# Causal masking of the row-maximum scores in the steady phases: cell-wise mask rows added to the stacked operands, with 32×32 mask products on the diagonal

A Trainium2 kernel in raw Bass, reviewed for correctness before it was run.

## The reference

~~~python
import numpy as np
import jax
import jax.numpy as jnp
def _softmax(x, axis=-1):
    return jax.nn.softmax(x, axis=axis)
def _gelu(x):
    return jax.nn.gelu(x, approximate=True)
def _silu(x):
    return jax.nn.silu(x)
def _sigmoid(x):
    return jax.nn.sigmoid(x)
def _layernorm(x, axis=-1, eps=1e-05):
    m = jnp.mean(x, axis=axis, keepdims=True)
    v = jnp.var(x, axis=axis, keepdims=True)
    return (x - m) / jnp.sqrt(v + eps)
def _scatter_add(tgt, idx, src, axis=0):
    return tgt.at[idx].add(src)
def _segment_sum(src, seg, n):
    return jax.ops.segment_sum(src, seg, n)
kernel_name = 'mk_decoder_preln_d1_seqx_r8_3f6fa4'
def setup_inputs(seed: int=0):
    np.random.seed(seed)
    _w = jnp.asarray
    def _rec_inputs():
        import jax
        import jax.numpy as jnp
        _rk = jax.random.key(seed)
        x = 0.0002417 + 0.9998 * jax.random.normal(jax.random.fold_in(_rk, 1), (16, 256, 128), jnp.float32)
        _lenS = 256 - jax.random.randint(jax.random.fold_in(_rk, 7), (16,), 0, max(1, 256 // 4) + 1, jnp.int32)
        _lenS2 = 64 - jax.random.randint(jax.random.fold_in(_rk, 8), (16,), 0, max(1, 64 // 4) + 1, jnp.int32)
        _ctx_1024P = jax.random.normal(jax.random.fold_in(_rk, 11), (16, 16, 128), jnp.float32)
        _ctx_1024c = jax.random.dirichlet(jax.random.fold_in(_rk, 511), 0.3 * jnp.ones((16,), jnp.float32), (16, 64))
        _ctx_1024t = jnp.einsum('bsk,bkd->bsd', _ctx_1024c, _ctx_1024P)
        _ctx_1024t = _ctx_1024t * jax.lax.rsqrt(jnp.mean(jnp.square(_ctx_1024t)) + 1e-12) * 0.953939
        ctx_1024 = 7.22013e-05 + 1.00017 * (_ctx_1024t + 0.3 * jax.random.normal(jax.random.fold_in(_rk, 611), (16, 64, 128), jnp.float32))
        return (x, ctx_1024)
    x, ctx_1024 = _rec_inputs()
    def _L0_attn_setup():
        import jax, jax.numpy as jnp
        import numpy as np
        NUM_HEADS = 16
        LN_EPS = 1e-05
        key = jax.random.key(seed)
        ks = jax.random.split(key, 5)
        B, S, E = (4, 128, 128)
        x = jax.random.normal(ks[0], (B, S, E), dtype=jnp.float32)
        Wq = jax.random.normal(ks[1], (E, E), dtype=jnp.float32) * E ** (-0.5)
        Wk = jax.random.normal(ks[2], (E, E), dtype=jnp.float32) * E ** (-0.5)
        Wv = jax.random.normal(ks[3], (E, E), dtype=jnp.float32) * E ** (-0.5)
        Wo = jax.random.normal(ks[4], (E, E), dtype=jnp.float32) * E ** (-0.5)
        gamma = jnp.ones((E,), dtype=jnp.float32)
        beta = jnp.zeros((E,), dtype=jnp.float32)
        return {'x': x, 'Wq': Wq, 'Wk': Wk, 'Wv': Wv, 'Wo': Wo, 'gamma': gamma, 'beta': beta}
    _L0_attn_all = _L0_attn_setup()
    _L0_attn_in = {k: v for k, v in _L0_attn_all.items() if k in ('Wq', 'Wk', 'Wv', 'Wo', 'gamma', 'beta')}
    del _L0_attn_all
    def _L0_xattn_setup():
        import jax, jax.numpy as jnp
        import numpy as np
        D_MODEL = 128
        B, S = (4, 256)
        key = jax.random.key(seed)
        ks = jax.random.split(key, 10)
        s = 1.0 / np.sqrt(D_MODEL)
        return {'k': jax.random.normal(ks[0], (B, S, D_MODEL), jnp.float32), 'v': jax.random.normal(ks[1], (B, S, D_MODEL), jnp.float32), 'q': jax.random.normal(ks[2], (B, S, D_MODEL), jnp.float32), 'Wk': jax.random.normal(ks[3], (D_MODEL, D_MODEL), jnp.float32) * s, 'Wv': jax.random.normal(ks[4], (D_MODEL, D_MODEL), jnp.float32) * s, 'bv': jnp.zeros((D_MODEL,), jnp.float32), 'Wq': jax.random.normal(ks[5], (D_MODEL, D_MODEL), jnp.float32) * s, 'bq': jnp.zeros((D_MODEL,), jnp.float32), 'Wo': jax.random.normal(ks[6], (D_MODEL, D_MODEL), jnp.float32) * s, 'bo': jnp.zeros((D_MODEL,), jnp.float32)}
    _L0_xattn_all = _L0_xattn_setup()
    _L0_xattn_in = {k: v for k, v in _L0_xattn_all.items() if k in ('Wk', 'Wv', 'bv', 'Wq', 'bq', 'Wo', 'bo')}
    del _L0_xattn_all
    def _L0_ffn_setup():
        import jax, jax.numpy as jnp
        import numpy as np
        ALPHA = 1.5
        TEMP = 1.0
        N_ITER = 25
        THRESH = 1e-09
        def entmax_bisect(X, alpha=ALPHA, n_iter=N_ITER):
            d = X.shape[-1]
            inv_am1 = 1.0 / (alpha - 1.0)
            Xs = X * (alpha - 1.0)
            max_val = jnp.max(Xs, axis=-1, keepdims=True)
            tau_lo = max_val - 1.0
            tau_hi = max_val - (1.0 / d) ** (alpha - 1.0)
            f_lo = jnp.sum(jnp.maximum(Xs - tau_lo, 0.0) ** inv_am1, axis=-1, keepdims=True) - 1.0
            def body(i, carry):
                tau_lo, dm, _ = carry
                dm = dm * 0.5
                tau_m = tau_lo + dm
                f_m = jnp.sum(jnp.maximum(Xs - tau_m, 0.0) ** inv_am1, axis=-1, keepdims=True) - 1.0
                tau_lo = jnp.where(f_m * f_lo >= 0.0, tau_m, tau_lo)
                return (tau_lo, dm, tau_m)
            dm0 = tau_hi - tau_lo
            _, _, tau_m = jax.lax.fori_loop(0, n_iter, body, (tau_lo, dm0, tau_lo))
            p = jnp.maximum(Xs - tau_m, 0.0) ** inv_am1
            return p / jnp.sum(p, axis=-1, keepdims=True)
        key = jax.random.key(seed)
        ks = jax.random.split(key, 8)
        B, S, D, E = (2, 128, 128, 8)
        F = 4 * D
        return {'x': jax.random.normal(ks[0], (B, S, D), jnp.float32), 'Wr': jax.random.normal(ks[1], (D, E), jnp.float32) * 0.02, 'br': jnp.zeros((E,), jnp.float32), 'W1': jax.random.normal(ks[2], (E, D, F), jnp.float32) * 0.02, 'b1': jnp.zeros((E, F), jnp.float32), 'W2': jax.random.normal(ks[3], (E, F, D), jnp.float32) * 0.02, 'b2': jnp.zeros((E, D), jnp.float32)}
    _L0_ffn_all = _L0_ffn_setup()
    _L0_ffn_in = {k: v for k, v in _L0_ffn_all.items() if k in ('Wr', 'br', 'W1', 'b1', 'W2', 'b2')}
    del _L0_ffn_all
    return {'x': x, 'ctx_1024': ctx_1024, 'L0_attn_Wq': _L0_attn_in['Wq'], 'L0_attn_Wk': _L0_attn_in['Wk'], 'L0_attn_Wv': _L0_attn_in['Wv'], 'L0_attn_Wo': _L0_attn_in['Wo'], 'L0_attn_gamma': _L0_attn_in['gamma'], 'L0_attn_beta': _L0_attn_in['beta'], 'L0_xattn_Wk': _L0_xattn_in['Wk'], 'L0_xattn_Wv': _L0_xattn_in['Wv'], 'L0_xattn_bv': _L0_xattn_in['bv'], 'L0_xattn_Wq': _L0_xattn_in['Wq'], 'L0_xattn_bq': _L0_xattn_in['bq'], 'L0_xattn_Wo': _L0_xattn_in['Wo'], 'L0_xattn_bo': _L0_xattn_in['bo'], 'L0_ffn_Wr': _L0_ffn_in['Wr'], 'L0_ffn_br': _L0_ffn_in['br'], 'L0_ffn_W1': _L0_ffn_in['W1'], 'L0_ffn_b1': _L0_ffn_in['b1'], 'L0_ffn_W2': _L0_ffn_in['W2'], 'L0_ffn_b2': _L0_ffn_in['b2']}
def reference(x, ctx_1024, L0_attn_Wq, L0_attn_Wk, L0_attn_Wv, L0_attn_Wo, L0_attn_gamma, L0_attn_beta, L0_xattn_Wk, L0_xattn_Wv, L0_xattn_bv, L0_xattn_Wq, L0_xattn_bq, L0_xattn_Wo, L0_xattn_bo, L0_ffn_Wr, L0_ffn_br, L0_ffn_W1, L0_ffn_b1, L0_ffn_W2, L0_ffn_b2):
    import jax
    import jax.numpy as jnp
    def _L0_attn_ref(x, Wq, Wk, Wv, Wo, gamma, beta):
        import jax, jax.numpy as jnp
        import numpy as np
        NUM_HEADS = 16
        LN_EPS = 1e-05
        B, S, E = x.shape
        H = NUM_HEADS
        D = E // H
        scale = 1.0 / D ** 0.5
        q = x @ Wq.T
        k = x @ Wk.T * scale
        v = x @ Wv.T
        qh = q.reshape(B, S, H, D)
        kh = k.reshape(B, S, H, D)
        qk = jnp.einsum('bthd,bshd->bhts', qh, kh)
        causal = jnp.tril(jnp.ones((S, S), dtype=bool))
        qk = jnp.where(causal, qk, -jnp.inf)
        attn = jax.nn.softmax(qk, axis=-1)
        vh = v.reshape(B, S, D, H)
        qkv = jnp.einsum('bsdh,bhts->bthd', vh, attn)
        qkv = qkv.reshape(B, S, E)
        mu = jnp.mean(qkv, axis=-1, keepdims=True)
        var = jnp.mean(jnp.square(qkv - mu), axis=-1, keepdims=True)
        ln = (qkv - mu) * jax.lax.rsqrt(var + LN_EPS) * gamma + beta
        return ln @ Wo.T
    def _L0_xattn_ref(k, v, q, Wk, Wv, bv, Wq, bq, Wo, bo):
        import jax, jax.numpy as jnp
        import numpy as np
        D_MODEL = 128
        B, S = (4, 256)
        kp = jnp.einsum('bsd,ed->bse', k, Wk)
        vp = jnp.einsum('bsd,ed->bse', v, Wv) + bv
        qp = jnp.einsum('bsd,ed->bse', q, Wq) + bq
        scale = 1.0 / jnp.sqrt(jnp.float32(kp.shape[-1]))
        scores = jnp.einsum('bqd,bkd->bqk', qp, kp) * scale
        probs = jax.nn.softmax(scores, axis=-1)
        ctx = jnp.einsum('bqk,bkd->bqd', probs, vp)
        return jnp.einsum('bqd,ed->bqe', ctx, Wo) + bo
    def _L0_ffn_ref(x, Wr, br, W1, b1, W2, b2):
        import jax, jax.numpy as jnp
        import numpy as np
        ALPHA = 1.5
        TEMP = 1.0
        N_ITER = 25
        THRESH = 1e-09
        def entmax_bisect(X, alpha=ALPHA, n_iter=N_ITER):
            d = X.shape[-1]
            inv_am1 = 1.0 / (alpha - 1.0)
            Xs = X * (alpha - 1.0)
            max_val = jnp.max(Xs, axis=-1, keepdims=True)
            tau_lo = max_val - 1.0
            tau_hi = max_val - (1.0 / d) ** (alpha - 1.0)
            f_lo = jnp.sum(jnp.maximum(Xs - tau_lo, 0.0) ** inv_am1, axis=-1, keepdims=True) - 1.0
            def body(i, carry):
                tau_lo, dm, _ = carry
                dm = dm * 0.5
                tau_m = tau_lo + dm
                f_m = jnp.sum(jnp.maximum(Xs - tau_m, 0.0) ** inv_am1, axis=-1, keepdims=True) - 1.0
                tau_lo = jnp.where(f_m * f_lo >= 0.0, tau_m, tau_lo)
                return (tau_lo, dm, tau_m)
            dm0 = tau_hi - tau_lo
            _, _, tau_m = jax.lax.fori_loop(0, n_iter, body, (tau_lo, dm0, tau_lo))
            p = jnp.maximum(Xs - tau_m, 0.0) ** inv_am1
            return p / jnp.sum(p, axis=-1, keepdims=True)
        B, S, D = x.shape
        xt = x.reshape(B * S, D)
        logits = (xt @ Wr + br) / TEMP
        gates = entmax_bisect(logits)
        gates = jnp.where(gates > THRESH, gates, 0.0)
        h = jax.nn.relu(jnp.einsum('td,edf->etf', xt, W1) + b1[:, None, :])
        y = jnp.einsum('etf,efd->etd', h, W2) + b2[:, None, :]
        out = jnp.einsum('etd,te->td', y, gates)
        return out.reshape(B, S, D)
    x = x + _L0_attn_ref(_layernorm(x, axis=-1), L0_attn_Wq, L0_attn_Wk, L0_attn_Wv, L0_attn_Wo, L0_attn_gamma, L0_attn_beta)
    x = x + _L0_xattn_ref(ctx_1024, ctx_1024, _layernorm(x, axis=-1), L0_xattn_Wk, L0_xattn_Wv, L0_xattn_bv, L0_xattn_Wq, L0_xattn_bq, L0_xattn_Wo, L0_xattn_bo)
    x = x + _L0_ffn_ref(_layernorm(x, axis=-1), L0_ffn_Wr, L0_ffn_br, L0_ffn_W1, L0_ffn_b1, L0_ffn_W2, L0_ffn_b2)
    return x
_drawn_inputs = setup_inputs
def setup_inputs(seed=0):
    import zlib
    import numpy as np
    out = dict(_drawn_inputs(seed))
    spreads = {'L0_attn_gamma': (1.0, 0.2),
     'L0_attn_beta': (0.0, 0.1),
     'L0_xattn_bv': (0.0, 0.1),
     'L0_xattn_bq': (0.0, 0.445),
     'L0_xattn_bo': (0.0, 0.1),
     'L0_ffn_br': (0.0, 0.676),
     'L0_ffn_b1': (0.0, 0.8),
     'L0_ffn_b2': (0.0, 0.326)}
    factors = {'L0_ffn_Wr': 3.372, 'L0_ffn_W1': 3.408, 'L0_ffn_W2': 2.718}
    for name, (base, spread) in spreads.items():
        noise = np.random.default_rng([zlib.crc32(name.encode()), seed]).standard_normal(out[name].shape)
        drawn = base * np.exp(spread * noise) if base else spread * noise
        out[name] = jnp.asarray(drawn.astype(out[name].dtype))
    for name, factor in factors.items():
        out[name] = (out[name] * factor).astype(out[name].dtype)
    return out
~~~

## The kernel before

This version passed the check below.

Parts that the change does not touch are left out, as marked.

~~~python
import concourse.bass as bass
from concourse import mybir
from contextlib import ExitStack
from typing import NamedTuple
F32 = mybir.dt.float32
F32R = mybir.dt.float32r
BF16 = mybir.dt.bfloat16
ALU = mybir.AluOpType
ACT = mybir.ActivationFunctionType
AX = mybir.AxisListType
P = 128
B, S, E = 16, 256, 128
C = 64
H, D = 16, 8
NE, F = 8, 512
FB = F // P
TOK = 2 * S
NT = TOK // P
NP = B * S // TOK
NG, NJ = 4, 4
ROWS = 4 * D
VW = 32
LN_EPS = 1e-5
K_SCALE = float(D) ** -0.5
C_SCALE = float(E) ** -0.5
MASKED = -1e30
YB = 3
CHUNKS = NE * FB
HB = 3
EARLY = 4
LAG = 2
SLOTS = CHUNKS + LAG + 16
# ... lines 33 to 41 left out
Z_STEPS = [
# ... lines 43 to 68 left out
A_STEPS = [
# ... lines 70 to 108 left out
X_STEPS = [
# ... lines 110 to 125 left out
G_STEPS = [
    Step("YT", 0, "m", pe=13.51, dve=13.01, sp=0.5),
]
FIRST = [
# ... lines 130 to 132 left out
    Step("masks", 0, "-", pool=0.25),
    Step("xwv", 0, "t", pe=0.25, act=0.5, dve=1.75),
    Step("constants", 0, "-", pool=0.5),
    Step("Q", 0, "u", pe=0.5, act=0.75, dve=0.5),
    Step("K", 0, "y", pe=0.75, act=1, dve=0.75, sp=0.25),
    Step("xwk", 0, "v", pe=1, act=1.25, dve=1.5),
    Step("SZ", 1, "-", dve=1, pool=0.75),
    Step("V", 0, "s", pe=1.25, dve=1.25),
    Step("cT", 0, "m", pe=1.5, act=1.5, dve=2),
    Step("wr", 0, "y", pe=1.75, act=2, dve=3.5),
    Step("kp", 0, "u", pe=2, act=1.75, dve=3.75),
    Step("MAX", 0, "s", pe=2.25, dve=2.25),
    Step("w1r", 0, "-", act=2.25, pool=1),
    Step("MAX", 1, "t", pe=2.5, dve=2.5),
    Step("w1r", 1, "-", act=2.5, pool=1.25),
    Step("MAX", 2, "s", pe=2.75, dve=2.75),
    Step("w1r", 2, "-", act=2.75, pool=1.5),
    Step("MAX", 3, "t", pe=3, dve=3),
    Step("w1r", 3, "-", act=3, pool=1.75),
    Step("MAX", 4, "s", pe=3.25, dve=3.25),
    Step("pairs", 0, "-", act=3.5, dve=5.5),
    Step("MAX", 5, "t", pe=3.5, dve=4),
    Step("MAX", 6, "s", pe=3.75, dve=4.25),
    Step("MAX", 7, "t", pe=4, dve=4.5),
    Step("MAX", 8, "s", pe=4.25, dve=4.75),
# ... lines 158 to 269 left out
TABLES = ("wo", "gwo", "xwk", "xwv", "xwo", "bias", "wr", "cT", "kp", "vp", "ka", "vo", "w1")
BY_HI = ("xwk", "xwv", "xwo", "wr", "cT", "kp", "vp", "ka", "vo", "w1")
FILL = {("MAX", 0): 2, ("MAX", 1): 2, ("MAX", 2): 2, ("MAX", 5): 2, ("MAX", 6): 2, ("MAX", 9): 3, ("MAX", 13): 3, ("MAX", 14): 1, ("MAX", 16): 5, ("MAX", 19): 4, ("MAX", 22): 3, ("MAX", 23): 4, ("MT", 0): 1, ("MT", 1): 1, ("MT", 3): 4, ("PT", 1): 1, ("PV", 1): 1, ("PV", 3): 1, ("PV", 6): 2, ("PV", 7): 1, ("SC", 0): 1, ("SC", 2): 5, ("SC", 4): 3, ("SC", 5): 1, ("SC", 8): 1, ("SC", 11): 2, ("SC", 16): 2, ("SC", 17): 2, ("SC", 18): 2, ("SC", 19): 5, ("T1", 0): 2, ("T2", 0): 2, ("T2", 1): 2, ("T3", 0): 1, ("XO", 1): 1, ("bias", 0): 1, ("cT", 0): 5, ("gwo", 0): 5, ("kp", 0): 3, ("vp", 0): 2, ("w1", 0): 2, ("w1", 6): 2, ("w1", 7): 1, ("xwk", 0): 3, ("xwv", 0): 4}
PER = {"T1": 1, "Q": 1, "K": 1, "V": 1, "MAX": 12, "MT": 2, "SC": 16}
BUFFERS = "stmuvy"
NO_BUFFER = "-"
class Phase:
    KINDS = [("W", "A", "Z"), ("X", "A", "Z"), ("X", "A", "Z", "G"), ("X", "A", "G"), ("X", "G"), ("G",)]
    LOOP, ROUNDS = 2, NP - 3
    def __init__(self, kind, g=None, f=None, a=None, z=None):
        self.g, self.f, self.a, self.z = g, f, a, z
        self.parts = self.KINDS[kind]
# ... lines 282 to 300 left out
    def in_order(self, engine):
        place = Step._fields.index(engine)
        return sorted([s for s in self.all if s[place] is not None], key=lambda s: s[place])
    def fill(self, step):
        return self.before[step.buf] + self.order[step.buf].index(step[0:2])
    def find(self, name, n=0):
# ... lines 307 to 313 left out
    def chain(self, h):
        return "ab"[h]
    def steps(self, engine, slot, late=None):
        place = Step._fields.index(engine)
        return [s for s in self.in_order(engine)
# ... lines 319 to 327 left out
def bass_decoder_layer(nc, x, ctx_in, wq, wk, wv, wo, gamma, beta, xwk, xwv, xbv, xwq, xbq, xwo, xbo,
# ... lines 329 to 333 left out
    with ctx:
        def sb(name, shape, dt=F32):
            return ctx.enter_context(nc.sbuf_tensor(name, shape, dt))
        def ps(name, shape):
            return ctx.enter_context(nc.psum_tensor(name, shape, F32))
        def sem(name):
            return ctx.enter_context(nc.semaphore(name))
# ... lines 341 to 378 left out
        q_hi, q_lo, k_hi, k_lo = (qk[:, n, :] for n in range(4))
        stacks = sb("stacks", [P, 2, NG, TOK], F32R)
        qs, ks = stacks[:, 0], stacks[:, 1]
        v_t = sb("v_t", [P, NT, H, VW])
        negmax = sb("negmax", [P, NT, H])
        nm_hi, nm_lo = q_hi[0:H, :], q_lo[0:H, :]
        prob = sb("prob", [P, 2, NJ, 3 * P])
        attT = sb("attT", [P, 2, NG, S])
        rden = sb("rden", [P, NT, H])
        att = sb("att", [P, NT, E])
# ... lines 389 to 400 left out
        w_in = sums[:, :, :, :].rearrange("p a k e -> p (a k) e")
        fT_hi = sb("fT_hi", [P, TOK], F32R)
        fT_lo = sb("fT_lo", [P, TOK], F32R)
        xT_hi, xT_lo = ({n: w[:, k * P:(k + 1) * P] for k, n in enumerate(("xwk", "xwv", "xwo"))}
                        for w in (fT_hi, fT_lo))
        h_hi = sb("h_hi", [P, HB, TOK], F32R)
        h_lo = sb("h_lo", [P, HB, TOK], F32R)
        with nc.sbuf_tensor("uT", [P, 2, TOK], F32R) as uT:
            uT_hi, uT_lo = uT[:, 0, :], uT[:, 1, :]
        y_sb = sb("y_sb", [P, YB, TOK])
        br_row = x1[0:1, 2, E // 2:E // 2 + NE]
        acc = sb("acc", [P, TOK])
        gate_b = sb("gate_b", [P, NE, TOK])
        stage = gate_b
        c_in = prob[:, 0, :, :].rearrange("p j t -> p (j t)")[:, 0:NP * E].rearrange("p (n e) -> p n e", e=E)
        b1_pairs = w2_lo[:, CHUNKS - 8:CHUNKS, :].rearrange("p c e -> p (c e)")
        xbo_pair, centre_r, share_r, ones_r = (w2_hi[:, CHUNKS - 4 + k, :] for k in range(4))
        whole = prob[:, 1, :, :].rearrange("p j t -> p (j t)")[:, 0:2 * F + E]
        (cT_hi, kp_hi, vp_hi), (cT_lo, kp_lo, vp_lo) = ([w[:, k, :] for k in range(3)] for w in (h_hi, h_lo))
        xs = sb("xs", [P, NT, NE])
        lmax = sb("lmax", [P, NT])
        below = sb("below", [P, NT, NE])
        over = sb("over", [P, NT * NE, NE])
        excess = sb("excess", [P, NT, NE])
        moments = sb("moments", [P, 3, NT, NE])
# ... lines 426 to 436 left out
        gate = sb("gate", [P, NT, NE])
        sbuf_s = ps("sbuf_s", [P, NJ, TOK])
        sbuf_m = ps("sbuf_m", [P, TOK])
        h_ps = ps("h_ps", [P, 2, TOK])
        y_ps = ps("y_ps", [P, TOK])
        ps_of = {"s": sbuf_s[:, 0, :], "t": sbuf_s[:, 2, :], "m": sbuf_m[:, :],
                 "u": h_ps[:, 0, :], "v": h_ps[:, 1, :], "y": y_ps[:, :]}
        halves = {"s": sbuf_s[:, 0:2, :], "t": sbuf_s[:, 2:4, :]}
        x_loaded = sem("x_loaded")
        xr_loaded = sem("xr_loaded")
# ... lines 447 to 469 left out
        dve_step = sem("dve_step")
        pool_step = sem("pool_step")
        full = {b: sem(f"full_{b}") for b in BUFFERS}
        free = {b: sem(f"free_{b}") for b in BUFFERS}
        var_made = {k: sem(f"var_made_{k}") for k in "zab"}
        vareps_made = {k: sem(f"vareps_made_{k}") for k in "zab"}
        rstd_made = {k: sem(f"rstd_made_{k}") for k in "zab"}
        normed = {k: sem(f"normed_{k}") for k in "zab"}
        hi_made = {k: sem(f"hi_made_{k}") for k in "zab"}
        stacked = sem("stacked")
        nm_stacked = [sem(f"nm_stacked_{b}") for b in range(2)]
        nm_cleared = sem("nm_cleared")
        pool_turn = sem("pool_turn")
        sp_turn = sem("sp_turn")
        prob_made = sem("prob_made")
        cmax_made = {k: sem(f"cmax_made_{k}") for k in "ab"}
        h_full = sem("h_full")
        hhi_made = sem("hhi_made")
        hlo_made = sem("hlo_made")
        second_done = sem("second_done")
        excess_made = sem("excess_made")
        y_made = sem("y_made")
        summed = sem("summed")
        g_spread = [sem(f"g_spread_{k}") for k in range(NE // 2)]
        kept_made = sem("kept_made")
# ... lines 495 to 499 left out
        def filled(eng, ph, step):
            eng.wait_ge(full[step.buf], ph.fill(step) + 1)
        def drained(eng, ph, name, n=0):
            step = ph.find(name, n)
            eng.wait_ge(free[step.buf], ph.fill(step) + 1)
        def words(ap):
            return ap.bitcast(F32)
        def pair_of_heads(n):
            return prob[:, n // 2 % 2, 2 * (n % 2):2 * (n % 2) + 2, :]
        def blocks(ap, first):
            b = ap.rearrange("p (c t) -> p c t", t=P)
            return b[:, 0:3:2, :] if first else b[:, 1, :]
        def stack_order(ap):
            return ap.rearrange("p (k g) -> p g k", g=NG)
        def as_w2(ap):
            return ap.rearrange("p n f -> p (n f)").rearrange("p (c d) -> p c d", d=E)
        SPLIT = {"T1": ("z", 0, 3), "Q": ("z", 1, 3), "K": ("z", 2, 3),
                 "TA": ("a", 0, 4), "T2": ("a", 1, 4), "PT": ("a", 2, 4), "T3": ("a", 3, 4)}
        SPLIT_BUF = {"T1": (tT_hi, tT_lo), "Q": (q_hi, q_lo), "K": (k_hi, k_lo), "TA": (tT_hi, tT_lo),
                     "T2": (tT_hi, tT_lo), "PT": (cpT_hi, cpT_lo), "T3": (fT_hi, fT_lo)}
        SPLIT_SCALE = {"K": K_SCALE}
        SPLIT_PLUS = ("TA", "T2", "T3")
        SPLIT_HALVES = ("TA", "T2", "PT", "T3")
        STACK_DMAS = 6
        Y_USER = [max(k for k in range(-NE, e) if (k % NE) % YB == e % YB) for e in range(NE)]
        SQUARE = {"wo": 3, "xwk": 4, "xwv": 5, "xwo": 6}
        def hi_wait(eng, ph, s):
            k, at, n = SPLIT[s.name]
            pair = ph.z_pair(s.name, s.n) if k == "z" else ph.a
            eng.wait_ge(hi_made[k if k == "z" else ph.chain(s.n)], pair * n + at + 1)
        def z_rows(ph, n):
            return (uT_hi, uT_lo) if ph.first and n else (tT_hi[:, :], tT_lo[:, :])
        def split_bufs(ph, s):
            return z_rows(ph, s.n) if s.name == "T1" else [v[:, :] for v in SPLIT_BUF[s.name]]
        def split_words(ph, s):
            if s.name not in SPLIT_HALVES:
                return slice(0, TOK)
            ks = ph.tiles(s.n)
            return slice(ks[0] * P, (ks[-1] + 1) * P)
        @block.sync
        def _(sp):
            def row(v):
                return v.rearrange("(a e) -> a e", a=1)
            sp.dma_start(x_t[:, :, :], x_v[:, 0:NT, :]).then_inc(x_loaded, 16)
            for n, w in enumerate([wq, wk, wv]):
                sp.dma_start(w_in[:, n, :], w).then_inc(wq_loaded, 16)
            for n, v in enumerate([gamma, beta, xbv, xbq]):
                sp.dma_start(vec_rows[n:n + 1, :], row(v)).then_inc(wq_loaded, 16)
            for n, w in enumerate([wo, xwk, xwv, xwo, xwq]):
                sp.dma_start(w_in[:, 3 + n, :], w).then_inc(w_loaded, 16)
            sp.dma_start(bias_rows[:, :], b2).then_inc(w_loaded, 16)
# ... lines 551 to 554 left out
            def stack_rows(ph, n):
                drained(sp, ph, "Q", n)
                for r, src in enumerate((q_hi, q_lo, q_hi)):
                    sp.dma_start(words(qs[r:P:4, :, :]), words(src)).then_inc(stacked, 16)
                sp.sem_inc(sp_turn, 1)
                drained(sp, ph, "K", n)
                for r, src in enumerate((k_hi, k_hi, k_lo)):
                    sp.dma_start(words(ks[r:P:4, :, :]), words(src)).then_inc(stacked, 16)
            def nm_rows(ph, n):
                drained(sp, ph, "MT", n)
                b = n % 2
                t = slice(b * S, (b + 1) * S)
                for r, src in enumerate((nm_hi, nm_lo)):
                    sp.dma_start(words(qs[3 + 4 * r:P:ROWS, :, t]), words(src[:, t])).then_inc(nm_stacked[b], 16)
            def spread_gates(ph):
                drained(sp, ph, "GT")
                sp.sem_inc(sp_turn, 1)
                if ph.g is not None:
                    sp.wait_ge(summed, ph.f * NE)
                for e in range(NE):
                    sp.dma_start(gate_b[:, e, :], gT[e:P:NE, :].unsqueeze(1).to_broadcast([P // NE, NE, TOK]))\
                      .then_inc(g_spread[e // 2], 16)
            def step(ph, s):
                name, n = s[0:2]
                if name == "K":
                    stack_rows(ph, n)
                if name == "MT":
                    nm_rows(ph, n)
                if (name, n) == ("SC", 15):
                    filled(sp, ph, s)
                    for r in range(2):
                        sp.dma_start(words(qs[3 + 4 * r:P:ROWS, :, :]).rearrange("p g (a b) -> p (g a) b", b=P),
                                     zeros[:, :, :].to_broadcast([NJ, NG * NT, P]))\
                          .then_inc(nm_cleared, 16)
                if name == "GT":
                    spread_gates(ph)
                if name == "YT":
                    drained(sp, ph, name, n)
                    sp.dma_start(out_v[:, bass.ts(ph.g, NT), :], kept).then_inc(stored, 16)
                if name == "XL":
                    sp.wait_ge(hi_made["z"], (ph.z + n) * 3 - 2)
                    sp.dma_start(x_t[:, :, :], x_v[:, bass.ts(ph.z + n, NT), :]).then_inc(x_loaded, 16)
                if name == "RL":
                    if ph.f is not None:
                        sp.wait_ge(var_made["a"], (ph.a * 3 - 1) * NT)
                    sp.dma_start(x_r[:, :, :], x_v[:, bass.ts(ph.a, NT), :]).then_inc(xr_loaded, 16)
                if name == "w1L":
                    sp.dma_start(stage[:, :, :], w1.rearrange("n d f -> d n f")).then_inc(w1_loaded, 16)
                    sp.dma_start(whole[:, 2 * F:2 * F + E], row(xbo).to_broadcast([P, E])).then_inc(b_loaded, 16)
                    sp.dma_start(whole[:, 0:2 * F], b1.rearrange("(a n) f -> a (n f)", n=2).unsqueeze(1)
                                 .to_broadcast([NE // 2, 32, 2 * F])).then_inc(b_loaded, 16)
                if name == "w2L":
                    sp.wait_ge(w1_lo_made, NE // 2)
# ... lines 608 to 616 left out
        def _(pool):
            pool.memset(ident[:, :], 0.0).then_inc(ident_made, 1)
            pool.wait_ge(ident_made, 1)
            pool.affine_select(out=ident[:, :], in_=ident[:, :], compare_op=ALU.not_equal, fill=1.0, base=0,
                               pattern=[[-1, P]], channel_multiplier=1).then_inc(ident_made, 1)
            pool.memset(eps_t[:, :], LN_EPS).then_inc(mask_base, 1)
            pool.memset(minus_half[:, :], -0.5).then_inc(mask_base, 1)
            pool.memset(half[:, :], 0.5).then_inc(mask_base, 1)
            pool.memset(minus_one[:, :], -1.0).then_inc(mask_base, 1)
            pool.wait_ge(mask_base, 4)
            pool.memset(causal[:, :, :], 0.0).then_inc(mask_base, 1)
            pool.tensor_copy(ident_bf[:, :], ident[:, :]).then_inc(filler_made, 1)
            pool.wait_ge(mask_base, 5)
            pool.affine_select(out=causal[:, :, :], in_=causal[:, :, :], compare_op=ALU.is_ge, fill=MASKED,
                               base=0, pattern=[[0, NG], [-1, P]], channel_multiplier=1).then_inc(filler_made, 1)
            steps_done = [0]
            def mark(ins):
# ... lines 634 to 637 left out
            def constants():
# ... lines 639 to 641 left out
                pool.wait_ge(mask_base, 7)
                pool.affine_select(out=centre, in_=centre, compare_op=ALU.not_equal, fill=1.0 - 1.0 / P,
                                   base=0, pattern=[[-1, P]], channel_multiplier=1).then_inc(base_made, 1)
                pool.wait_ge(base_made, 3)
                pool.tensor_copy(centre_r, centre).then_inc(base_made, 1)
                pool.tensor_copy(share_r, share).then_inc(base_made, 1)
                pool.tensor_copy(ones_r, ones).then_inc(base_made, 1)
            def masks():
                pool.memset(words(qs[:, :, :]), 0.0).then_inc(const_made, 1)
                pool.memset(words(ks[:, :, :]), 1.0).then_inc(const_made, 1)
                pool.memset(v_t[:, :, :, :], 0.0).then_inc(mask_base, 1)
                pool.wait_ge(mask_base, 6)
                pool.memset(v_t[:, :, :, D:D + 1], 1.0).then_inc(const_made, 1)
                pool.memset(cp[:, :, :], 0.0).then_inc(const_made, 1)
                pool.memset(zeros[:, :, :], 0.0).then_inc(const_made, 1)
            def mask(ph, s):
                drained(pool, ph, "SC", s.n)
                pool.sem_inc(pool_turn, 1)
                v = pair_of_heads(s.n)[:, :, 0:2 * P]
                pool.affine_select(out=v, in_=v, compare_op=ALU.is_ge, fill=0.0, base=0,
                                   pattern=[[0, 2], [0, 2], [1, P]], channel_multiplier=-1).then_inc(prob_made, 1)
            def inverse_deviation(k, at, ks, on):
                w = slice(ks[0], ks[-1] + 1)
                pool.wait_ge(var_made[on], at * NT + NT)
                pool.tensor_tensor(vareps[k][:, w], mv[k][:, w, 1], eps_t[:, w], ALU.add).then_inc(vareps_made[on], 1)
                pool.tensor_tensor(drop0[k][:, w], mv[k][:, w, 0], minus_one[:, w], ALU.mult).then_inc(vareps_made[on], 1)
                pool.wait_ge(vareps_made[on], at * 3 + 2)
                pool.tensor_tensor(rstd[k][:, w], vareps[k][:, w], minus_half[:, w], ALU.pow).then_inc(vareps_made[on], 1)
                pool.wait_ge(vareps_made[on], at * 3 + 3)
                pool.tensor_tensor(drop[k][:, w], drop0[k][:, w], rstd[k][:, w], ALU.mult).then_inc(rstd_made[on], 1)
            def sum_of_eight(out, src, rows):
                mark(pool.tensor_tensor(halves4[:, 0:rows, :], src[:, :, 0:4], src[:, :, 4:8], ALU.add))
                settle()
                mark(pool.tensor_tensor(halves2[:, 0:rows, :], halves4[:, 0:rows, 0:2], halves4[:, 0:rows, 2:4], ALU.add))
                settle()
                mark(pool.tensor_tensor(out, halves2[:, 0:rows, 0], halves2[:, 0:rows, 1], ALU.add))
                settle()
            count, first, second = power[:, 0, :], power[:, 1, :], power[:, 2, :]
            def threshold(ph, n):
                if n == 0:
                    pool.wait_ge(excess_made, ph.f + 1)
                    pool.sem_inc(pool_turn, 1)
                    mark(pool.tensor_scalar(moments[:, 0, :, :], excess[:, :, :], 1.0, None, ALU.is_lt))
                    settle()
                    mark(pool.tensor_tensor(moments[:, 1, :, :], moments[:, 0, :, :], below[:, :, :], ALU.mult))
# ... lines 687 to 691 left out
                if n == 1:
                    mark(pool.tensor_scalar(disc[:, 0, :], second, 1.0, None, ALU.subtract))
                    mark(pool.tensor_tensor(disc[:, 1, :], first, first, ALU.mult))
                    mark(pool.tensor_tensor(part[:, :, :], below[:, :, :],
                                            count.unsqueeze(2).to_broadcast([P, NT, NE]), ALU.mult))
                    settle()
                    mark(pool.tensor_tensor(disc[:, 2, :], disc[:, 0, :], count, ALU.mult))
                    settle()
                    mark(pool.tensor_tensor(disc[:, 0, :], disc[:, 1, :], disc[:, 2, :], ALU.subtract))
                    settle()
                    mark(pool.tensor_scalar(disc[:, 1, :], disc[:, 0, :], 0.0, None, ALU.max))
                    settle()
                    mark(pool.tensor_tensor(root[:, :], disc[:, 1, :], half[:, :], ALU.pow))
                    settle()
                    mark(pool.tensor_tensor(bound[:, :], first, root[:, :], ALU.subtract))
                    settle()
                if n == 2:
                    mark(pool.tensor_tensor(part2[:, :, :], part[:, :, :],
                                            bound[:, :].unsqueeze(2).to_broadcast([P, NT, NE]), ALU.subtract))
                    settle()
                    mark(pool.tensor_scalar(part[:, :, :], part2[:, :, :], 0.0, None, ALU.max))
                    settle()
                    mark(pool.tensor_tensor(part2[:, :, :], part[:, :, :], part[:, :, :], ALU.mult))
                    settle()
                    sum_of_eight(mass[:, :], part2[:, :, :], NT)
                    pool.sem_inc(gate_turn, 1)
            def weigh(ph, e):
                y = y_sb[:, e % YB, :]
                pool.wait_ge(y_made, ph.f * NE + e + 1)
                pool.wait_ge(g_spread[e // 2], ph.f * 32 + 32)
                if e == 0:
                    if ph.g is not None:
                        filled(pool, ph, ph.find("YT"))
                    pool.tensor_tensor(acc[:, :], y, gate_b[:, e, :], ALU.mult).then_inc(summed, 1)
                else:
                    mark(pool.tensor_tensor(y, y, gate_b[:, e, :], ALU.mult))
                    settle()
                    pool.wait_ge(summed, ph.f * NE + e)
                    pool.tensor_tensor(acc[:, :], acc[:, :], y, ALU.add).then_inc(summed, 1)
            def step(ph, s):
                name, n = s[0:2]
                if name == "SC":
                    mask(ph, s)
                if name == "SZ":
# ... lines 736 to 746 left out
                if name == "w1r":
                    c = slice(2 * n, 2 * n + 2)
                    pool.wait_ge(w1_hi_made, n + 1)
                    pool.tensor_tensor(w1_lo[:, c, :], stage[:, c, :], w1_hi[:, c, :], ALU.subtract).then_inc(w1_lo_made, 1)
                if name == "w2":
                    c = slice(8 * n, 8 * n + 8)
                    pool.wait_ge(w2_hi_made, n + 1)
                    pool.tensor_tensor(w2_lo[:, c, :], as_w2(stage[:, :, :])[:, c, :], w2_hi[:, c, :],
                                       ALU.subtract).then_inc(w2_lo_made, 1)
                if name == "masks":
                    masks()
                if name == "constants":
                    constants()
            def body(ph):
                for t in range(SLOTS):
                    for s in ph.steps("pool", t):
                        step(ph, s)
                settle()
                pool.sem_inc(pool_turn, 1)
                pool.sem_clear(pool_step)
                steps_done[0] = 0
            run_phases(pool, body)
        @block.tensor
        def _(pe):
            def three(out_ap, w_hi, w_lo, m_hi, m_lo, start=True, stop=True):
                pe.matmul(out_ap, w_hi, m_lo, start=start, stop=False)
                pe.matmul(out_ap, w_lo, m_hi, start=False, stop=False)
                return pe.matmul(out_ap, w_hi, m_hi, start=False, stop=stop)
            pe.wait_ge(ident_made, 2)
            pe.wait_ge(wq_loaded, 16 * 7)
            for n in range(3):
                pe.transpose(sbuf_s[:, n, 0:P], w_in[:, n, :], ident[:, :])
            pe.transpose(sbuf_s[:, 3, 0:4], vec_rows[:, :], ident[0:4, 0:4]).then_inc(set_full, 1)
            pe.wait_ge(filler_made, 2)
            pe.wait_ge(set_free, 1)
            def transposes(dst, src, ks=range(NT)):
                for k in ks:
                    last = pe.transpose(dst[:, k * P:(k + 1) * P], src[:, k, :], ident[:, :])
                return last
            def centred(dst, w, bias_row, at):
                pe.matmul(dst, centre, w, start=True, stop=False)
                return pe.matmul(dst, share[at:at + 1, :], bias_row, start=False, stop=True)
            def project_rows(dst, t_hi, t_lo, w_hi, w_lo, ks=range(NT)):
                for k in ks:
                    w = slice(k * P, (k + 1) * P)
                    last = three(dst[:, w], t_hi[:, w], t_lo[:, w], w_hi, w_lo)
                return last
            def keep_clock(dst):
                pe.matmul(dst, ident_bf[:, :], causal[:, :, :], start=True, stop=True)
            def heads_of(ph, n):
                return range(NJ) if ph.f is not None else range(2 * (n % 2), 2 * (n % 2) + 2)
            def max_scores(ph, m):
                pair, n = ph.z_pair("MAX", m), m % 12
                b, kind = divmod(n // 2, 3)
                tile = 2 * b + (kind > 0)
                js = heads_of(ph, n)
                if n == 0:
                    pe.wait_ge(stacked, (pair + 1) * 16 * STACK_DMAS)
                    if ph.first and pair == 0:
                        pe.wait_ge(const_made, 5)
                    else:
                        pe.wait_ge(nm_cleared, pair * 32)
                gs, width = (range(NG), P) if kind == 0 else (range(2 * kind - 2, 2 * kind), S)
                for at, g in enumerate(gs):
                    for j in js:
                        r = slice(ROWS * j, ROWS * (j + 1))
                        pe.matmul(sbuf_s[:, j, at * width:(at + 1) * width],
                                  qs[r, g, tile * P:(tile + 1) * P], ks[r, g, b * S:b * S + width],
                                  start=(at == 0), stop=True, skip_group_check=(at > 0))
                for j in js:
                    diagonal = sbuf_s[:, j, :].rearrange("p (g s) -> p g s", s=width)[:, :, width - P:width]
                    last = pe.matmul(diagonal, ident_bf[:, :], causal[:, 0:len(gs), :],
                                     start=False, stop=True, skip_group_check=True)
                    if j == 1 and len(js) == NJ:
                        last.then_inc(full["s"], 1)
                return last
            def scores(ph, n):
                pair, n = ph.sc_pair(n), n % 16
                js = heads_of(ph, n)
                b, g = divmod(n // 2, NG)
                if n % 8 == 0:
                    pe.wait_ge(nm_stacked[b], pair * 32 + 32)
                for first in (True, False):
                    for j in js:
                        r = slice(ROWS * j, ROWS * (j + 1))
                        k0, q0, w = (0, 0, S) if first else (P, P, P)
                        last = pe.matmul(blocks(sbuf_s[:, j, 0:3 * P], first), ks[r, g, b * S + k0:b * S + k0 + P],
                                         qs[r, g, b * S + q0:b * S + q0 + w], start=True, stop=True)
                        if not first and j == 1 and len(js) == NJ:
                            last.then_inc(full["s"], 1)
                return last
            def values(ph, n, dst):
                b, g = divmod(n, NG)
                pe.wait_ge(prob_made, ph.a * 16 + 2 * n + 2)
                for first in (True, False):
                    for j in range(NJ):
                        o = dst[VW * j:VW * (j + 1), :]
                        last = pe.matmul(o[:, 0:S] if first else o[:, P:S], v_t[:, 2 * b + (not first), g * NJ + j, :],
                                         blocks(prob[:, n % 2, j, :], first), start=first, stop=True,
                                         skip_group_check=not first)
                return last
            def step(ph, s):
                name, n, buf = s[0:3]
                quad = name in ("MAX", "SC") and ph.f is not None
                if quad and n % 2:
                    return
                before = ph.fill(s)
                if not (isinstance(before, int) and before == 0):
                    pe.wait_ge(free[buf], before)
                dst = ps_of[buf]
                if ph.f is None:
                    for _ in range(FILL.get((name, n), 0)):
                        keep_clock(dst)
# ... lines 860 to 872 left out
                if quad:
                    odd = ph.find(name, n + 1)
                    behind = ph.fill(odd)
                    if not (isinstance(behind, int) and behind == 0):
                        pe.wait_ge(free["t"], behind)
# ... lines 878 to 967 left out
                if name == "vo":
# ... lines 969 to 972 left out
                    for k in range(NT):
                        w = slice(k * P, (k + 1) * P)
                        three(dst[:, w], vp_hi[:, w], vp_lo[:, w], xT_hi["xwo"], xT_lo["xwo"], stop=False)
                        last = pe.matmul(dst[:, w], ones_r[0:2, :], xbo_pair[0:2, :], start=False, stop=True)
                last.then_inc(full[buf], 1)
            def first_product(ph, c):
                e, fb = divmod(c, FB)
# ... lines 980 to 1007 left out
        def _(act):
# ... lines 1009 to 1011 left out
            act.activation(wT_hi[:, 2, :].rearrange("p (h d) -> p h d", d=D),
                           sbuf_s[:, 2, 0:P].rearrange("p (d h) -> p h d", h=H), ACT.Copy)
            act.activation(vec[:, :], sbuf_s[:, 3, 0:4], ACT.Copy).then_inc(set_hi, 1)
            def table(ph, s):
                name, n, buf = s[0:3]
# ... lines 1017 to 1039 left out
                ins.then_inc(table_hi, 1)
            def normalise(k, at, out, src, ks, on):
                act.wait_ge(rstd_made[on], at + 1)
                for n in ks:
                    ins = act.activation(out[:, n, :], src[:, n, :], ACT.Identity,
                                         bias=drop[k][:, n:n + 1], scale=rstd[k][:, n:n + 1])
                ins.then_inc(normed[on], 1)
            def step(ph, s):
# ... lines 1048 to 1093 left out
                if name == "PV":
                    filled(act, ph, s)
                    act.activation(attT[:, n // NG, n % NG, :], ps_of[buf][:, 0:S], ACT.Copy).then_inc(free[buf], 1)
                if name == "XS":
                    act.wait_ge(cmax_made[ph.chain(n)], ph.a + 1)
# ... lines 1099 to 1127 left out
        def _(dve):
# ... lines 1129 to 1154 left out
            def table(ph, s):
# ... lines 1156 to 1189 left out
                ins.then_inc(free[buf], 1)
            def statistics(k, src, ks, on):
                for n in ks:
                    mark(dve.bn_stats(st6[k][:, n, :], src[:, n, :]))
                settle()
                for n in ks:
                    dve.bn_aggr(mv[k][:, n, :], st6[k][:, n, :]).then_inc(var_made[on], NT // len(ks))
            def step(ph, s):
                name, n, buf = s[0:3]
# ... lines 1199 to 1243 left out
                if name == "MAX":
# ... lines 1245 to 1249 left out
                    dve.tensor_reduce(negmax[:, tile, :].rearrange("p (j g) -> p j g", g=NG)[:, j:j + 2, gs],
                                      halves[buf].rearrange("p j (g s) -> p j g s", g=NG if kind == 0 else 2),
                                      AX.X, ALU.max, negate=True).then_inc(free[buf], 1)
                if name == "MT":
                    filled(dve, ph, s)
# ... lines 1255 to 1258 left out
                if name == "BT":
# ... lines 1260 to 1263 left out
                    dve.tensor_tensor(att[:, n, :].rearrange("p (h d) -> p h d", d=D), v[:, :, 0:D],
                                      rden[:, n, :].unsqueeze(2).to_broadcast([P, H, D]), ALU.mult).then_inc(free[buf], 1)
                if name == "WO":
                    filled(dve, ph, s)
# ... lines 1268 to 1271 left out
                if name == "XS":
                    filled(dve, ph, s)
                    ks = slice(ph.tiles(n)[0], ph.tiles(n)[-1] + 1)
                    dve.tensor_reduce(cmax[:, ks], src[:, 0:NT * C].rearrange("p (k c) -> p k c", c=C)[:, ks, :], AX.X,
                                      ALU.max, negate=True).then_inc(cmax_made[ph.chain(n)], 1)
                if name == "XO":
                    settle()
# ... lines 1279 to 1315 left out
            def gates(ph):
# ... lines 1317 to 1325 left out
                dve.tensor_copy(gate_r[:, :, :].rearrange("p k (r e) -> p k r e", e=NE),
                                gate[:, :, :].unsqueeze(2).to_broadcast([P, NT, P // NE, NE])).then_inc(gate_made, 1)
            def hidden_lo(ph, c):
                dve.wait_ge(hhi_made, ph.f * CHUNKS + c + 1)
# ... lines 1330 to 1341 left out
_INS = ["x", "ctx_1024", "L0_attn_Wq", "L0_attn_Wk", "L0_attn_Wv", "L0_attn_Wo", "L0_attn_gamma", "L0_attn_beta",
        "L0_xattn_Wk", "L0_xattn_Wv", "L0_xattn_bv", "L0_xattn_Wq", "L0_xattn_bq", "L0_xattn_Wo", "L0_xattn_bo",
        "L0_ffn_Wr", "L0_ffn_br", "L0_ffn_W1", "L0_ffn_b1", "L0_ffn_W2", "L0_ffn_b2"]
_OUTS = [((B, S, E), "float32")]
def kernel(**inputs):
# ... lines 1347 to 1352 left out
    for name in _INS:
        a = _np.ascontiguousarray(inputs[name])
        arrays[f"in_{name}_dram"] = a
        args.append(nc.dram_tensor(f"in_{name}_dram", a.shape, _mybir.dt.from_np(a.dtype), kind="ExternalInput").ap())
    for i, (shape, dtype) in enumerate(_OUTS):
        dt = _mybir.dt.from_np(_np.dtype(dtype))
        args.append(nc.dram_tensor(f"out_{i}_dram", shape, dt, kind="ExternalOutput").ap())
# ... lines 1360 to 1363 left out
~~~

## The change

The causal mask in `max_scores` was added by one full-array identity product per bank, which occupies all four PE row groups. The new version puts a coarse mask into the six unused contraction rows of each 32-row group of `qs` and `ks`, so every score product already masks whole 32×32 cells above the diagonal. Only the four diagonal cells of each tile then need an explicit triangle, added by 32×32 products in the row group that owns the bank. The rows are built once on GpSimd in the idle `acc` buffer and spread by DMA after the first pair's last score step.

~~~diff
--- before.py
+++ after.py
@@ -141,8 +141,9 @@
     Step("cT", 0, "m", pe=1.5, act=1.5, dve=2),
     Step("wr", 0, "y", pe=1.75, act=2, dve=3.5),
     Step("kp", 0, "u", pe=2, act=1.75, dve=3.75),
     Step("MAX", 0, "s", pe=2.25, dve=2.25),
+    Step("cells", 0, "-", pool=0.99),
     Step("w1r", 0, "-", act=2.25, pool=1),
     Step("MAX", 1, "t", pe=2.5, dve=2.5),
     Step("w1r", 1, "-", act=2.5, pool=1.25),
     Step("MAX", 2, "s", pe=2.75, dve=2.75),
@@ -409,8 +410,9 @@
             uT_hi, uT_lo = uT[:, 0, :], uT[:, 1, :]
         y_sb = sb("y_sb", [P, YB, TOK])
         br_row = x1[0:1, 2, E // 2:E // 2 + NE]
         acc = sb("acc", [P, TOK])
+        cell_rows = acc[0:ROWS, :].rearrange("p (a s) -> p a s", a=2)
         gate_b = sb("gate_b", [P, NE, TOK])
         stage = gate_b
         c_in = prob[:, 0, :, :].rearrange("p j t -> p (j t)")[:, 0:NP * E].rearrange("p (n e) -> p n e", e=E)
         b1_pairs = w2_lo[:, CHUNKS - 8:CHUNKS, :].rearrange("p c e -> p (c e)")
@@ -478,8 +480,10 @@
         hi_made = {k: sem(f"hi_made_{k}") for k in "zab"}
         stacked = sem("stacked")
         nm_stacked = [sem(f"nm_stacked_{b}") for b in range(2)]
         nm_cleared = sem("nm_cleared")
+        cells_made = sem("cells_made")
+        cells_loaded = sem("cells_loaded")
         pool_turn = sem("pool_turn")
         sp_turn = sem("sp_turn")
         prob_made = sem("prob_made")
         cmax_made = {k: sem(f"cmax_made_{k}") for k in "ab"}
@@ -520,8 +524,10 @@
         SPLIT_SCALE = {"K": K_SCALE}
         SPLIT_PLUS = ("TA", "T2", "T3")
         SPLIT_HALVES = ("TA", "T2", "PT", "T3")
         STACK_DMAS = 6
+        CELL = 32
+        CELL_DMAS = 8
         Y_USER = [max(k for k in range(-NE, e) if (k % NE) % YB == e % YB) for e in range(NE)]
         SQUARE = {"wo": 3, "xwk": 4, "xwv": 5, "xwo": 6}
         def hi_wait(eng, ph, s):
             k, at, n = SPLIT[s.name]
@@ -565,8 +571,16 @@
                 b = n % 2
                 t = slice(b * S, (b + 1) * S)
                 for r, src in enumerate((nm_hi, nm_lo)):
                     sp.dma_start(words(qs[3 + 4 * r:P:ROWS, :, t]), words(src[:, t])).then_inc(nm_stacked[b], 16)
+            def spread_cells():
+                sp.wait_ge(cells_made, 5)
+                for j in range(NJ):
+                    r = slice(ROWS * j + 11, ROWS * (j + 1), 4)
+                    for a, dst in enumerate((qs, ks)):
+                        sp.dma_start(words(dst[r, :, :]).rearrange("p g (b s) -> p (g b) s", s=S),
+                                     cell_rows[11:ROWS:4, a, :].unsqueeze(1).to_broadcast([6, 2 * NG, S]))\
+                          .then_inc(cells_loaded, 16)
             def spread_gates(ph):
                 drained(sp, ph, "GT")
                 sp.sem_inc(sp_turn, 1)
                 if ph.g is not None:
@@ -585,8 +599,10 @@
                     for r in range(2):
                         sp.dma_start(words(qs[3 + 4 * r:P:ROWS, :, :]).rearrange("p g (a b) -> p (g a) b", b=P),
                                      zeros[:, :, :].to_broadcast([NJ, NG * NT, P]))\
                           .then_inc(nm_cleared, 16)
+                    if ph.first:
+                        spread_cells()
                 if name == "GT":
                     spread_gates(ph)
                 if name == "YT":
                     drained(sp, ph, name, n)
@@ -653,8 +669,22 @@
                 pool.wait_ge(mask_base, 6)
                 pool.memset(v_t[:, :, :, D:D + 1], 1.0).then_inc(const_made, 1)
                 pool.memset(cp[:, :, :], 0.0).then_inc(const_made, 1)
                 pool.memset(zeros[:, :, :], 0.0).then_inc(const_made, 1)
+            def cells():
+                u, v = (cell_rows[:, a, :] for a in range(2))
+                at = [[3 * CELL, 2], [1, P]]
+                back = [[-3 * CELL, 2], [-1, P]]
+                pool.memset(u, 1.0).then_inc(cells_made, 1)
+                pool.memset(v, MASKED).then_inc(cells_made, 1)
+                pool.wait_ge(cells_made, 2)
+                pool.affine_select(out=u, in_=u, compare_op=ALU.is_ge, fill=0.0, base=88, pattern=at,
+                                   channel_multiplier=-8).then_inc(cells_made, 1)
+                pool.affine_select(out=v, in_=v, compare_op=ALU.is_ge, fill=0.0, base=88 - CELL, pattern=at,
+                                   channel_multiplier=-8).then_inc(cells_made, 1)
+                pool.wait_ge(cells_made, 4)
+                pool.affine_select(out=u, in_=u, compare_op=ALU.is_ge, fill=0.0, base=CELL - 1 - 88, pattern=back,
+                                   channel_multiplier=8).then_inc(cells_made, 1)
             def mask(ph, s):
                 drained(pool, ph, "SC", s.n)
                 pool.sem_inc(pool_turn, 1)
                 v = pair_of_heads(s.n)[:, :, 0:2 * P]
@@ -719,8 +749,10 @@
                 y = y_sb[:, e % YB, :]
                 pool.wait_ge(y_made, ph.f * NE + e + 1)
                 pool.wait_ge(g_spread[e // 2], ph.f * 32 + 32)
                 if e == 0:
+                    if ph.g is None:
+                        pool.wait_ge(cells_loaded, 16 * CELL_DMAS)
                     if ph.g is not None:
                         filled(pool, ph, ph.find("YT"))
                     pool.tensor_tensor(acc[:, :], y, gate_b[:, e, :], ALU.mult).then_inc(summed, 1)
                 else:
@@ -756,8 +788,10 @@
                 if name == "masks":
                     masks()
                 if name == "constants":
                     constants()
+                if name == "cells":
+                    cells()
             def body(ph):
                 for t in range(SLOTS):
                     for s in ph.steps("pool", t):
                         step(ph, s)
@@ -805,21 +839,33 @@
                     if ph.first and pair == 0:
                         pe.wait_ge(const_made, 5)
                     else:
                         pe.wait_ge(nm_cleared, pair * 32)
+                    if ph.first and pair == 1:
+                        pe.wait_ge(cells_loaded, 16 * CELL_DMAS)
                 gs, width = (range(NG), P) if kind == 0 else (range(2 * kind - 2, 2 * kind), S)
                 for at, g in enumerate(gs):
                     for j in js:
                         r = slice(ROWS * j, ROWS * (j + 1))
                         pe.matmul(sbuf_s[:, j, at * width:(at + 1) * width],
                                   qs[r, g, tile * P:(tile + 1) * P], ks[r, g, b * S:b * S + width],
                                   start=(at == 0), stop=True, skip_group_check=(at > 0))
+                if ph.f is not None:
+                    for c in range(NJ):
+                        rows = slice(CELL * c, CELL * (c + 1))
+                        for j in js:
+                            t = slice(CELL * j, CELL * (j + 1))
+                            diagonal = sbuf_s[rows, j, :].rearrange("p (g s) -> p g s", s=width)
+                            last = pe.matmul(diagonal[:, :, width - P + CELL * c:width - P + CELL * (c + 1)],
+                                             ident_bf[t, t], causal[t, 0:len(gs), t],
+                                             start=False, stop=True, skip_group_check=True)
+                            if c == NJ - 1 and j == 1:
+                                last.then_inc(full["s"], 1)
+                    return last
                 for j in js:
                     diagonal = sbuf_s[:, j, :].rearrange("p (g s) -> p g s", s=width)[:, :, width - P:width]
                     last = pe.matmul(diagonal, ident_bf[:, :], causal[:, 0:len(gs), :],
                                      start=False, stop=True, skip_group_check=True)
-                    if j == 1 and len(js) == NJ:
-                        last.then_inc(full["s"], 1)
                 return last
             def scores(ph, n):
                 pair, n = ph.sc_pair(n), n % 16
                 js = heads_of(ph, n)
~~~

## The check

The check is the build for the chip, then a run in the instruction-level simulator with its race detector on. The run must end, and the outputs must be finite and agree with the reference within bounds. The ways it can end:

A. it passes
B. a data race: two accesses to the same memory (SBUF, PSUM or DRAM) that nothing orders, a PSUM bank conflict among them
C. a semaphore race: a wait that different increments can meet, or an increment or clear that is not ordered with a wait and can change what the wait sees
D. deadlock or hang: instructions wait on each other for ever, whether the build finds the cycle, the simulator stops, or the run times out
E. NaN or inf turns up in an output or on the way
F. wrong values: finite, but they differ from the reference by more than the check allows
G. a read of memory that was never written or still holds another tile's data, or an access out of bounds
H. the build refuses the kernel: no space, an operand or instruction that the hardware rules do not allow, or a check of the builder such as low-precision accumulation
I. the chip stops the program with an error

## The review, before the run

**Mask algebra.** The spare rows are p = 11, 15, …, 31, so 8p − 88 = 32i for i = 0..5.
- After both selects, `u` is 1 where 32i ≤ s + 96a ≤ 32i + 31. Tile a=0 uses i = cell 0..3. Tile a=1 uses i = 3..5 for cells 0..2, and its cell 3 has no row.
- `v` is MASKED where s + 96a ≥ 32(i+1).
- Query a=0, key a=0: row i masks s ≥ 32(i+1), and i=3 masks nothing. Correct.
- Query a=1, key a=1: i=3,4,5 mask s ≥ 32, 64, 96. Correct.
- Query a=1, key a=0: `v` rows 3..5 are all zero, so nothing is masked. Correct.
- Query a=0, key a=1 would be incomplete, but neither MAX (kind 0 has width P) nor `scores` computes it.

**Effect on SC.** The rows also enter `scores`. Those cells become exp(about −1e30) = 0, and the affine select zeroes them anyway. In the first phase pair 1 is masked twice, giving −2e30, still finite. There is no 0·inf.

**Diagonal cells.** `ident_bf[t, t]` is I32, and `causal[t, 0:len(gs), t]` is the same triangle for every j. The output at `width - P + CELL * c` on partitions 32c is the diagonal cell. Shapes are [32, 4, 32] or [32, 2, 32], so N is 128 or 64.

**PSUM bits and banks.** The first M=128 product with `start=(at == 0)` clears all four quadrants, and later products set bits on every column. The `start=False` cells therefore add. Row group j always writes bank j, and different c are different quadrants, so the row-tile collision in the Trainium skill's PSUM page does not arise. K=32 tiles at partition 96 and M=32 outputs at 96 both exist already, in `scores` and `values`. Their combination is new but is listed as legal by the TensorE page.

**`full` counts.** c is the outer loop. At c=3, j=1 every product into banks 0 and 1 has been issued, and that product increments `full["s"]`. The returned c=3, j=3 product takes the closing increment, as before. The increment removed from the old branch was dead there, since js has length 2 when `ph.f` is None.

**`cells_made`.** Two memsets, wait 2; two selects, wait 4; one select makes 5. SP waits for 5. No other increment can meet these waits.

**`cells_loaded`.** 4 × 2 DMAs × 16 = 128 = `16 * CELL_DMAS`, issued once under `ph.first`. Both waits ask for the full total.

**`qs`/`ks` ordering.**
- The memsets precede PE's `const_made` wait of 5. SP writes after `filled` on SC 15, so earlier PE reads are finished.
- Rows 11..31 step 4 are disjoint from `stack_rows` (0,1,2 mod 4) and the nm rows (3, 7).
- PE waits at MAX 12, where pair is 1. Later reads follow in PE program order.
- Nothing rewrites the cell rows in later phases.

**Deadlock.** The new PE wait sits beside the existing `nm_cleared` wait, and both are fed from SP's SC 15 step. `cells_made` comes from early Pool work. No cycle.

**`acc` reuse.** Pool writes it in phase 0, and DMA reads it. The first `weigh` at e=0 has `ph.g is None` and waits for `cells_loaded`. Phases with `g` set come later in Pool's program. `uT` is 4 KiB and `y_sb`, allocated next, is 6 KiB, so `acc` should lie beyond the freed `uT` bytes.

**DMA and select shapes.** `slice(32j+11, 32(j+1), 4)` gives six rows. The destination is [6, 8, 256], and the source broadcasts to the same shape. Existing selects already use a pattern that splits a 256-wide dimension.

**Numerics.** −1e30 is written as raw F32 words and read as F32R. Any rounding leaves it hugely negative, and u is exactly 0 or 1.

**Least trusted.** An alias of `acc` in omitted lines live during phase 0 is the least certain point. The builder's inference of a combined row and column tile is next.

Chances: A 86%, B 4%, C 1%, D 1%, E 1%, F 3%, G 1%, H 3%, I 0%.

Forecast: A.

## The result

The version passed the check. It also gave the right result on a Trainium2 chip.

## Which parts matter

Each of these was run through the same check:

- the change without its part at lines 569 to 589 (from `def spread_gates(ph):`) of the kernel before: deadlocked ("DeadlockException: Deadlock detected! / simulate(): machine quiescent with 71 timeline(s) still parked — deadlock: /   core 0 I-106: parked on SemWait { wait: SyncWait { sync_type: semaphore, id: 136, ant_name: Some("free_u"), wait_mode: sem_ge_imm, wait_value: Some(11), wait_reg: None }, receive_overhead_ns: 0 }")
- the change without its part at lines 816 to 821 (from `for j in js:`) of the kernel before: passed the check

## Why

**Outcome.** The full version passed the check and gave the right result on a Trainium2 chip.

**The rows reach PE in time.** SP issues `spread_cells()` at SC 15, after `filled(sp, ph, s)` and the `nm_cleared` transfers. PE waits at the start of pair 1's MAX steps with `pe.wait_ge(cells_loaded, 16 * CELL_DMAS)`, and all later reads of `qs` and `ks` follow it in PE's program. Four values of j times two destinations give 8 transfers and 128 increments, exactly the count waited for. With `CELL_DMAS = 7` the wait could pass while one transfer was still landing; with 9 it could never pass (neither run).

**The run without lines 569 to 589.** In code order, PE's wait stands ahead of pair 1's products. Pool's wait stands in `weigh`, at e = 0 of a phase with `ph.g is None`. SP's transfers, the only increments of `cells_loaded`, are missing from that run. Both waits stay, so PE waits for increments that nobody issues. The reported wait on `free_u` for 11 is one of 71 parked timelines. It does not name `cells_loaded`, and which engine holds it is not shown.

**Reuse of `acc`.** GpSimd fills `cell_rows` and SP waits for `cells_made` to reach 5, which is two memsets and three selects. The first write of `acc` as an accumulator sits behind `pool.wait_ge(cells_loaded, 16 * CELL_DMAS)`. Without that wait Pool's write would have to rely on an indirect order after the transfers' read, for example through PE's wait on the same semaphore (not run).

**Which cells are masked.** On row p = 11 + 4i, `u` is 1 for s + 96a from 32i to 32i + 31, and `v` is MASKED from 32(i + 1) on. Same-tile pairs lose exactly the cells above the diagonal; the second query tile loses nothing of the first key tile. The rows start at 11, so `stack_rows` (0, 1, 2 modulo 4) and the maximum rows (3 and 7 of each 32) miss them. A start of 7 would have overwritten a maximum row (not run).

**Masking twice.** The run without lines 816 to 821 keeps the full diagonal product and the cell rows together, and it passed. The overlap, down to −2e30, therefore did no harm in that check.

**PSUM.** `ident_bf[t, t]` with `t` taken from j keeps row group j in bank j, the same group that wrote the scores there. Taking `t` from c would have sent other row groups into the banks whose scores row group j wrote (not run). The score products write all 128 partitions first, so `start=False` adds. The increment at `c == NJ - 1 and j == 1` comes once; without the test on c it would come four times.

**What stays open.** A row maximum is only a shift in the softmax, and `affine_select` masks the probabilities separately. A future cell left unmasked in MAX could therefore pass unseen. Masking an allowed cell is tested better, since the same rows enter `scores`. That no future cell is missed rests on the algebra more than on the pass. That nothing else used `acc` early rests on the passing run, as parts of the kernel are omitted.

## On a chip

The chip run of this version gave the right result, so for that run nothing is left open. In general, the Trainium skill's page "PSUM — Partial Sum Buffer" says that different row tiles of one tiling mode writing one bank and quadrant at the same time raise an error, or give silently wrong sums at one or two columns; the new products avoid this by tying row group j to bank j. No run shown tells whether the simulator would have caught that collision.

## The review in hindsight

The forecast was right. Three steps decided it: the cell algebra worked out for each pair of tiles, the count of 8 transfers against `16 * CELL_DMAS`, and the observation that row group j always writes bank j. The review also said that masking twice stays finite, with no 0·inf, and the run with the old diagonal products kept bears this out.

Its least trusted point, an alias of `acc` in the omitted lines, could not be closed by reading; the passing run with the race detector on shows no conflict there.

One thing is missing. The review proved which cells are masked, but did not say that the check is weak on a missed future cell in MAX, because the maximum only shifts the softmax and the probabilities are masked again. That does not touch the forecast, but it limits what a pass proves about the mask.

## What to carry to other kernels

When spare contraction rows are used to carry a mask, write out the row formula for every pair of query and key tiles, and check every other product that reads the same operands. When a one-time setup is spread by DMA, count transfers times 16 against each wait: with the transfers left out, the run above deadlocked, and the wait shown from its report was not on the setup's semaphore. When a full-array product is split into 32-row tiles, check that different row groups of one tiling mode do not write one PSUM bank and quadrant without a wait or an explicit drain between them.
